# A change to a kernel

A Trainium2 kernel in raw Bass. Each change is traced through the code before it is run; then its result is given, and at the end why.

## The inputs

From the reference program:

~~~python
kernel_name = 'mk_gnn_ffn_d1_gnn_r8_c554b6'
~~~

The reference program's inputs, by name, type and shape:

~~~text
x: float32 [1250, 768]
src: int32 [20000]
dst: int32 [20000]
L0_gnn_Wsrc: float32 [2, 768, 768]
L0_gnn_bsrc: float32 [2, 768]
L0_gnn_Wdst: float32 [2, 768, 768]
L0_gnn_bdst: float32 [2, 768]
L0_gnn_attn: float32 [2, 8, 96]
L0_gnn_ln_w: float32 [2, 768]
L0_gnn_ln_b: float32 [2, 768]
L0_gnn_on_w: float32 [768]
L0_gnn_on_b: float32 [768]
L0_ffn_ln1_w: float32 [768]
L0_ffn_ln1_b: float32 [768]
L0_ffn_ln2_w: float32 [768]
L0_ffn_ln2_b: float32 [768]
L0_ffn_attn_qkv_w: float32 [768, 2304]
L0_ffn_attn_qkv_b: float32 [2304]
L0_ffn_attn_proj_w: float32 [768, 768]
L0_ffn_attn_proj_b: float32 [768]
L0_ffn_w_g: float32 [768, 8]
L0_ffn_exp_fc_w: float32 [8, 768, 3072]
L0_ffn_exp_fc_b: float32 [8, 1, 3072]
L0_ffn_exp_proj_w: float32 [8, 3072, 768]
L0_ffn_exp_proj_b: float32 [8, 1, 768]
~~~

## The kernel

This version passes the check below. Parts that the changes do not touch are left out, as marked.

~~~python
from contextlib import ExitStack
import concourse.bass as bass
from concourse import mybir
ALU = mybir.AluOpType
ACT = mybir.ActivationFunctionType
AX = mybir.AxisListType
F32 = mybir.dt.float32
F32R = mybir.dt.float32r
BF16 = mybir.dt.bfloat16
I32 = mybir.dt.int32
U32 = mybir.dt.uint32
N, D = 1250, 768
P, NT = 125, 10
KC = D // 128
# ... lines 15 to 21 stand in the diff
CH = 16
CE = E // CH
NH, HD = 12, 64
PAIRS = NH // 2
NX, F = 8, 4 * D
CAP = 390
SLOTS = NX * CAP
FG = 12
FJ = F // 128 // FG
ROWS = [(0, 128), (128, 128), (256, 128), (384, 6)]
# ... lines 32 to 36 left out
def past(t, n):
    return not isinstance(t, int) or t >= n
class Chain:
    def __init__(self, eng, sem, base=0):
        self.eng, self.sem, self.base, self.n = eng, sem, base, 0
    def do(self, ins):
        ins.then_inc(self.sem, 1)
        self.n += 1
    def wait(self):
        self.eng.wait_ge(self.sem, self.base + self.n)
# ... lines 47 to 49 left out
def laps(eng, n, body):
    body(0)
    with eng.Fori(1, n) as i:
        body(i)
def build(nc, a, out):
    with ExitStack() as top:
        def sb(name, shape, dt=F32, ctx=top):
            return ctx.enter_context(nc.sbuf_tensor(name, shape, dt))
        def ps(name, shape, ctx, dt=F32):
            return ctx.enter_context(nc.psum_tensor(name, shape, dt))
        live = []
        def sem(name):
            live.append(nc.alloc_semaphore(name=name))
            return live[-1]
# ... lines 64 to 73 left out
        hs_dram = dram("hs_dram", (N, DX))
        hd_dram = dram("hd_dram", (N, DX))
        logit_dram = dram("logit_dram", (GH, ETP * EP))
# ... lines 77 to 89 left out
        lanes = sb("lanes", [128, P], F32, edge)
        src_item = sb("src_item", [128, ITEMS], I32, edge)
        dst_idx = sb("dst_idx", [128, ETP], I32, edge)
        dst_rel = sb("dst_rel", [128, ITEMS], F32, edge)
# ... lines 94 to 98 left out
        def layer_norm(ch, source, dest, temps, w=None, b=None):
# ... lines 100 to 107 left out
            nc.vector.tensor_scalar(rstd[:, :], mv[:, :, 1], LN_EPS, None, ALU.add).then_inc(var_ready, 1)
# ... lines 109 to 124 left out
        def norm_temps(ctx, name):
            return (sb(f"{name}_stats", [P, NT, 12], F32, ctx), sb(f"{name}_mv", [P, NT, 2], F32, ctx),
                    sb(f"{name}_rstd", [P, NT], F32, ctx), sem(f"{name}_var_ready"), sem(f"{name}_std_ready"))
        def turn_pe(pe, source, bank, turned, taken):
            k = 0
            for c in range(KC):
                for t0, n in GROUPS:
                    if k >= len(bank):
                        pe.wait_ge(taken, k - len(bank) + 1)
                    for t in range(n):
                        ins = nc.tensor.transpose(bank[k % len(bank)][:, t * P:t * P + P],
                                                  source[:, t0 + t, c * 128:c * 128 + 128], ident[0:P, 0:P])
                    ins.then_inc(turned, 1)
                    k += 1
        def turn_act(act, dest, bank, turned, taken):
            k = 0
            for c in range(KC):
                for t0, n in GROUPS:
                    act.wait_ge(turned, k + 1)
                    nc.scalar.copy(dest[:, c, t0 * P:(t0 + n) * P], bank[k % len(bank)][:, 0:n * P]).then_inc(taken, 1)
                    k += 1
        TURNS = KC * len(GROUPS)
        with ExitStack() as ctx:
# ... lines 148 to 169 left out
            x_in, src_in, dst_in, dc_in = sem("x_in"), sem("src_in"), sem("dst_in"), sem("dc_in")
            padded, consts, iota_done = sem("padded"), sem("consts"), sem("iota_done")
            v0, src_turned, dst_turned = sem("v0"), sem("src_turned"), sem("dst_turned")
            floats, dst_f_ready, first_ready, below_ready, cut_ready = (
                sem("floats"), sem("dst_f_ready"), sem("first_ready"), sem("below_ready"), sem("cut_ready"))
            pair_ready, pair_out, pair_in, zeroed = sem("pair_ready"), sem("pair_out"), sem("pair_in"), sem("zeroed")
            full = ET - 1 - 128
            with nc.Block() as block:
                @block.sync
                def _(sp):
                    sp.dma_start(x[:, :, :], rows(a["x"])).then_inc(x_in, 16)
                    sp.wait_ge(padded, 2)
                    for name, ra, rb, s in (("src", rows_a, rows_b, src_in), ("dst", drows_a, drows_b, dst_in)):
                        v = a[name]
                        sp.dma_start(ra[:, :], v[0:128 * EP].rearrange("(t e) -> t e", e=EP)).then_inc(s, 16)
# ... lines 185 to 196 left out
                def _(act):
                    act.wait_ge(consts, 3)
                    act.dma_start(slot_in[0:SLOTS, :].rearrange("(p r) d -> p r d", p=120),
                                  zero[:, :].unsqueeze(1).to_broadcast([120, SLOTS // 120, D])).then_inc(zeroed, 16)
# ... lines 201 to 231 left out
                def _(dve):
# ... lines 233 to 275 left out
                    dve.wait_ge(dc_in, 16 * GH)
# ... lines 277 to 284 left out
                    dve.sem_inc(pair_ready, 1)
# ... lines 286 to 293 left out
        with nc.Fori(0, L) as l:
            with ExitStack() as ctx:
# ... lines 296 to 302 left out
                w_in, b_in, turned, taken = sem("w_in"), sem("b_in"), sem("turned"), sem("taken")
                lin_done, v1 = sem("lin_done"), sem("v1_")
                stored = [sem(f"stored{k}_") for k in range(2)]
                PER = 3
                with nc.Block() as block:
                    @block.sync
                    def _(sp):
# ... lines 310 to 312 left out
                        for k, name in enumerate(("bsrc", "bdst")):
                            sp.dma_start(bias[:, k, :], spread(a[f"L0_gnn_{name}"][bass.ds(l, 1)].rearrange("a d -> (a d)"), P)).then_inc(b_in, 16)
                        sp.dma_start(att[:, :], spread(a["L0_gnn_attn"][bass.ds(l, 1)].rearrange("a h d -> (a h d)"), P)
                                     ).then_inc(b_in, 16)
                        for t in range(NT):
                            for k, table in enumerate((hs_dram, hd_dram)):
                                sp.wait_ge(v1, PER * (2 * t + k + 1) + 1)
                                sp.dma_start(table[t * P:t * P + P, :], rowx[k][:, :]).then_inc(stored[k], 16)
# ... lines 321 to 323 left out
                    def _(pe):
# ... lines 325 to 327 left out
                        for m in range(2 * NT):
# ... lines 329 to 331 left out
                            for half in range(2):
                                for c in range(KC):
                                    ins = nc.tensor.matmul(bank[2 * (m % 4) + half][0:P, 0:384],
                                                           hT[:, c, t * P:t * P + P],
                                                           w[k][:, c, 384 * half:384 * half + 384],
                                                           start=(c == 0), stop=(c == KC - 1))
                            ins.then_inc(lin_done, 1)
# ... lines 339 to 342 left out
                    def _(dve):
                        ch = Chain(dve, v1)
                        dve.wait_ge(b_in, 48)
                        ch.link(nc.vector.tensor_scalar(att[:, :], att[:, :], SLOPE, None, ALU.mult))
                        for m in range(2 * NT):
                            t, k = m // 2, m % 2
                            r = rowx[k]
                            dve.wait_ge(lin_done, m + 1)
                            if t:
                                dve.wait_ge(stored[k], 16 * t)
                            nc.vector.tensor_tensor(r[:, 0:384], bank[2 * (m % 4)][0:P, 0:384], bias[:, k, 0:384],
                                                    ALU.add)
                            ch.link(nc.vector.tensor_tensor(r[:, 384:D], bank[2 * (m % 4) + 1][0:P, 0:384],
                                                            bias[:, k, 384:D], ALU.add))
                            ch.link(nc.vector.tensor_tensor(prod[:, :], r[:, 0:D], att[:, :], ALU.mult))
                            ch.link(nc.vector.tensor_reduce(r[:, D:DX], prod[:, :].rearrange("p (h d) -> p h d", h=GH),
# ... lines 359 to 376 stand in the diff
                picked, handed = sem("picked"), sem("handed")
                got = [sem(f"got{k}_") for k in range(R)]
                z_ready, z_turned, relu_done, l_done, l_taken, l_out = (
                    sem("z_ready"), sem("z_turned"), sem("relu_done"), sem("l_done"),
                    sem("l_taken"), sem("l_out"))
                with nc.Block() as block:
                    @block.sync
                    def _(sp):
                        sp.dma_start(arow[:, :], a["L0_gnn_attn"][bass.ds(l, 1)].rearrange("a h d -> (a h d)")
# ... lines 386 to 395 stand in the diff
                        pool.wait_ge(mask0, 1)
                        nc.gpsimd.affine_select(out=a8[:, :, :], in_=a8[:, :, :], compare_op=ALU.is_ge, fill=0.0, base=0,
                                                pattern=[[128, KC], [-GD, GH]], channel_multiplier=1).then_inc(mask0, 1)
                        pool.wait_ge(mask0, 2)
                        nc.gpsimd.affine_select(out=a8[:, :, :], in_=a8[:, :, :], compare_op=ALU.is_ge, fill=0.0,
# ... lines 401 to 419 stand in the diff
                        dve.wait_ge(a_turned, 1)
                        nc.vector.tensor_copy(acol[:, :], ap_[:, 0:KC]).then_inc(v2, 1)
                        dve.wait_ge(v2, 1)
                        dve.wait_ge(mask0, 3)
# ... lines 424 to 442 stand in the diff
                        nc.tensor.transpose(ap_[:, 0:KC], arow[:, :], ident[0:KC, 0:KC]).then_inc(a_turned, 1)
                        pe.wait_ge(a8_ready, 1)
                        def turn(t, j):
                            pe.wait_ge(z_ready, t + 1)
                            if past(t, 2):
                                pe.wait_ge(relu_done, t - 1)
                            for c in range(KC):
                                ins = nc.tensor.transpose(zt[j % 2][:, c * 128:c * 128 + 128],
                                                          gs[:, j, c * 128:c * 128 + 128], ident[:, :])
# ... lines 452 to 460 stand in the diff
                            nc.tensor.matmul(at, gs[:, j, D:DX], ident[:, :], start=False, stop=True
                                             ).then_inc(l_done, 1)
                        def lap(i):
                            for j in range(R):
                                turn(R * i + j, j)
                                if j:
                                    logits(R * i + j - 1, i, j - 1)
                            logits(R * i + R - 1, i, R - 1)
                        laps(pe, LAPS, lap)
                    @block.scalar
                    def _(act):
                        def lap(i):
                            for j in range(R):
                                t = R * i + j
                                act.wait_ge(z_turned, t + 1)
                                if past(t, 2):
                                    act.wait_ge(l_done, t - 1)
                                nc.scalar.activation(rz[:, j % 2, 0:512], zt[j % 2][:, 0:512], ACT.Relu)
                                nc.scalar.activation(rz[:, j % 2, 512:D], zt[j % 2][:, 512:D], ACT.Relu
                                                     ).then_inc(relu_done, 1)
                        laps(act, LAPS, lap)
                end_stage()
            with ExitStack() as ctx:
# ... lines 484 to 493 left out
                lt_in, v3, ends_ready, ends_out, ends_in, tops_ready, tops_out, tops_in = (
                    sem(n) for n in ("lt_in", "v3_", "ends_ready", "ends_out", "ends_in", "tops_ready",
                                          "tops_out", "tops_in"))
                less_ready, ex_ready, ex_out, blank_ready = (
                    sem("less_ready"), sem("ex_ready"), sem("ex_out"), sem("blank_ready"))
                with nc.Block() as block:
                    @block.sync
                    def _(sp):
                        for g in range(GH):
                            sp.dma_start(lt[g * CH:g * CH + CH, :],
                                         logit_dram[g, 0:E].rearrange("(c e) -> c e", e=CE)).then_inc(lt_in, 16)
# ... lines 505 to 507 left out
                        sp.dma_start(ends8[:, :], pair_dram.rearrange("(h c) k -> h (c k)", h=GH)).then_inc(ends_in, 16)
                        sp.wait_ge(tops_ready, 1)
                        sp.dma_start(top_dram.rearrange("(h c) k -> h (c k)", h=GH), fwd8[:, :]).then_inc(tops_out, 16)
# ... lines 511 to 518 left out
                        sp.wait_ge(ex_out, 16 * (GH + 1))
# ... lines 520 to 524 left out
                    def _(dve):
                        ch = Chain(dve, v3)
                        nc.vector.memset(blank[:, :], 0.0).then_inc(blank_ready, 1)
                        dve.wait_ge(lt_in, 16 * GH)
                        ch.do(nc.vector.tensor_tensor_scan(fwd[:, :], change[:, 0:CE], lt[:, :], -BIG, ALU.add, ALU.max))
                        ch.do(nc.vector.tensor_tensor_scan(bwd[:, ::-1], change[:, CE:0:-1], lt[:, ::-1], -BIG,
                                                           ALU.add, ALU.max))
# ... lines 532 to 536 left out
                        dve.sem_inc(ends_ready, 1)
                        dve.wait_ge(ends_in, 16)
                        ch.do(nc.vector.tensor_tensor_scan(fwd8[:, :], change2[:, 0:2 * CH], ends8[:, :], -BIG,
                                                           ALU.add, ALU.max))
                        ch.do(nc.vector.tensor_tensor_scan(bwd8[:, ::-1], change2[:, 2 * CH:0:-1], ends8[:, ::-1], -BIG,
                                                           ALU.add, ALU.max))
                        ch.wait()
                        nc.vector.tensor_tensor(fwd8[:, :], fwd8[:, :], bwd8[:, :], ALU.max).then_inc(tops_ready, 1)
                        dve.wait_ge(tops_in, 16)
                        for k, e in enumerate((0, CE - 1)):
                            ch.link(nc.vector.tensor_scalar(pen[:, :], dstc[:, :], dstc[:, e:e + 1], -BIG,
                                                            ALU.not_equal, ALU.mult))
                            ch.link(nc.vector.scalar_tensor_tensor(out=fwd[:, :], in0=pen[:, :], scalar=tops[:, k:k + 1],
                                                                   in1=fwd[:, :], op0=ALU.add, op1=ALU.max))
                        ch.link(nc.vector.tensor_tensor(fwd[:, :], lt[:, :], fwd[:, :], ALU.subtract))
# ... lines 552 to 559 stand in the diff
                cur = sb("curb", [128, R], I32, ctx)
                oh = sb("oh", [128, R, P], F32, ctx)
                exr = sb("exr", [GH, 2, Q * EP], F32, ctx)
                exT = sb("exT", [128, ITEMS, GH], F32, ctx)
                sinv = sb("sinv", [P, NT, GH], F32, ctx)
                neg = sb("neg", [P, 2, D], F32, ctx)
# ... lines 566 to 579 stand in the diff
                        sp.dma_start(lnw[:, :], spread(a["L0_gnn_ln_w"][bass.ds(l, 1)].rearrange("a d -> (a d)"), P)).then_inc(ln_in, 16)
                        sp.dma_start(lnb[:, :], spread(a["L0_gnn_ln_b"][bass.ds(l, 1)].rearrange("a d -> (a d)"), P)).then_inc(ln_in, 16)
                        for q in range(4):
                            if q >= 2:
                                sp.wait_ge(ex_turned, q - 1)
                            sp.dma_start(exr[:, q % 2, :], ex_dram[:, q * Q * EP:(q + 1) * Q * EP]
                                         ).then_inc(ex_in[q % 2], 16)
                    @block.gpsimd
                    def _(pool):
                        def lap(i):
                            for j in range(R):
                                t = R * i + j
                                if past(t, R):
                                    pool.wait_ge(summed, t - R + 1)
                                nc.gpsimd.tensor_copy(cur[:, j:j + 1], src_item[:, bass.ds(t, 1)]).then_inc(picked, 1)
                                pool.wait_ge(picked, t + 1)
                                pool.sem_inc(handed, 1)
                                nc.gpsimd.indirect_dma_start(
# ... lines 598 to 627 stand in the diff
                        root(act, temps)
                    @block.vector
                    def _(dve):
                        ch = Chain(dve, v4)
                        ch.do(nc.vector.memset(acc[:, :, :], 0.0))
                        ch.do(nc.vector.memset(exT[:, ETP + NT - 1:, :], 0.0))
# ... lines 634 to 663 stand in the diff
                                weigh(t, i, j)
                                if past(t, 1):
                                    add(t - 1, (j - 1) % R)
                        laps(dve, LAPS, lap)
                        add(ITEMS - 1, R - 1)
                        dve.wait_ge(added, ITEMS)
                        ch = Chain(dve, v5)
                        ch.link(nc.vector.tensor_scalar(sinv[:, :, :], acc[:, :, D:DX], 1e-30, None, ALU.max))
                        ch.link(nc.vector.reciprocal(sinv[:, :, :], sinv[:, :, :]))
                        for t in range(NT):
                            o3 = acc[:, t, 0:D].rearrange("p (h d) -> p h d", h=GH)
                            ch.do(nc.vector.tensor_tensor(o3, o3, sinv[:, t, :].unsqueeze(2).to_broadcast([P, GH, GD]),
                                                          ALU.mult))
                        ch.wait()
                        def elu_tail(t):
                            dve.wait_ge(exp_done, t + 1)
                            ch.link(nc.vector.scalar_tensor_tensor(out=acc[:, t, 0:D], in0=acc[:, t, 0:D], scalar=0.0,
                                                                   in1=neg[:, t % 2, :], op0=ALU.max, op1=ALU.add))
                            ch.do(nc.vector.scalar_tensor_tensor(out=h[:, t, :], in0=acc[:, t, 0:D], scalar=-1.0,
                                                                 in1=h[:, t, :], op0=ALU.add, op1=ALU.add))
                        for t in range(NT):
                            nc.vector.tensor_scalar(neg[:, t % 2, :], acc[:, t, 0:D], 0.0, None, ALU.min
                                                    ).then_inc(neg_ready, 1)
# ... lines 687 to 694 left out
        with ExitStack() as ctx:
# ... lines 696 to 699 left out
            on_in, v6 = sem("on_in"), sem("v6")
# ... lines 701 to 719 left out
        with ExitStack() as ctx:
# ... lines 721 to 736 left out
            part = sb("part", [P, 2, 3], F32, ctx)
# ... lines 738 to 741 left out
            S = [ps(f"S{k}_", [128, 3, 512], ctx) for k in range(2)]
            O = [ps(f"O{k}_", [128, 512], ctx) for k in range(2)]
            banks = [S[k][:, b, :] for k in range(2) for b in range(3)]
            (ln1_in, v7, normed, turned, taken, brow_in, b_turned, b_taken, bv_in, masks, w_in, qk_done, v_done,
             qk_taken, v_taken, s_done, low_ready, p_ready, p_turned, pt_act, pt_dve, o_done, o_taken, v8) = (
                sem(n) for n in ("ln1_in", "v7", "t_normed", "t_turned", "t_taken", "brow_in", "b_turned",
# ... lines 748 to 757 left out
            with nc.Block() as block:
                @block.sync
                def _(sp):
# ... lines 761 to 765 left out
                    def lap(i):
                        if past(i, 1):
                            sp.wait_ge(v_done, 3 * i)
                        for k in range(3):
                            sp.dma_start(wp[:, :, k, :], qkv_w[:, :, k, bass.ds(i * 128, 128)]).then_inc(w_in, 16)
# ... lines 771 to 781 left out
                def _(pe):
# ... lines 783 to 797 left out
                    def lap(i):
                        pe.wait_ge(w_in, 48 * (i + 1))
                        for k in range(2):
                            for b, (s, m) in enumerate(CHUNKS):
                                for c in range(KC):
                                    ins = nc.tensor.matmul(S[k][:, b, 0:m], wp[:, c, k, :], tT[:, c, s:s + m],
                                                           start=(c == 0), stop=(c == KC - 1))
                            ins.then_inc(qk_done, 1)
                        pe.wait_ge(qk_taken, 6 * i + 3)
                        for b, (t0, m) in enumerate(GROUPS):
                            for t in range(m):
                                for c in range(KC):
                                    ins = nc.tensor.matmul(S[0][0:P, b, t * 128:t * 128 + 128],
                                                           tT[:, c, (t0 + t) * P:(t0 + t) * P + P], wp[:, c, 2, :],
                                                           start=(c == 0), stop=(c == KC - 1))
                            ins.then_inc(v_done, 1)
# ... lines 814 to 816 left out
                        for n in range(IT + 1):
# ... lines 818 to 822 left out
                            if n < IT:
                                pe.wait_ge(p_ready, IT * i + n + 1)
                                for b, m in groups(n):
                                    for t in range(m):
                                        ins = nc.tensor.transpose(
# ... lines 828 to 830 left out
                            if n >= 1:
# ... lines 832 to 837 left out
                                for t in range(qi + 1):
                                    ins = nc.tensor.matmul(O[m % 2][0:P, 0:HD],
# ... lines 840 to 845 left out
                def _(act):
# ... lines 847 to 849 left out
                    def lap(i):
                        for k, to in enumerate((qT, kT)):
                            act.wait_ge(qk_done, 2 * i + k + 1)
                            for b, (s, m) in enumerate(CHUNKS):
                                nc.scalar.activation(to[:, s:s + m], S[k][:, b, 0:m], ACT.Identity,
                                                     bias=bcol[:, bass.ds(i + k * KC, 1)]).then_inc(qk_taken, 1)
                        for n in range(IT + 1):
                            if n < IT:
                                act.wait_ge(low_ready, IT * i + n + 1)
                                if n >= 2 or past(i, 1):
                                    act.wait_ge(p_turned, IT * i + n - 1)
                                    act.wait_ge(pt_dve, IT * i + n - 1)
                                for b, m in groups(n):
                                    ins = nc.scalar.activation(prob[:, n % 2, 4 * b * P:(4 * b + m) * P],
                                                               S[n % 2][0:P, b, 0:m * P], ACT.Exp,
                                                               bias=low[:, n % 2:n % 2 + 1], scale=HD ** -0.5,
                                                               accum_out=part[:, n % 2, b:b + 1])
                                ins.then_inc(p_ready, 1)
                            if n >= 1:
                                m = n - 1
                                act.wait_ge(p_turned, IT * i + m + 1)
                                if m >= 2 or past(i, 1):
                                    act.wait_ge(o_done, IT * i + m - 1)
                                k = groups(m)[0][1] * P
                                nc.scalar.copy(pT[:, m % 2, 0, 0:k], S[m % 2][0:P, 0, 0:k]).then_inc(pt_act, 1)
                    laps(act, PAIRS, lap)
                @block.vector
                def _(dve):
# ... lines 878 to 884 left out
                    def lap(i):
# ... lines 886 to 926 left out
        with ExitStack() as ctx:
# ... lines 928 to 935 left out
            wo_in, b_in, turned, taken, done, v9 = (
                sem(n) for n in ("wo_in", "bo_in", "o_turned", "oT_taken", "proj_done", "v9"))
            with nc.Block() as block:
# ... lines 939 to 946 left out
                def _(pe):
# ... lines 948 to 950 left out
                    for t in range(NT):
                        if t >= 4:
                            pe.wait_ge(v9, 3 * (t - 4) + 1)
                        for k in range(2):
                            for c in range(KC):
                                ins = nc.tensor.matmul(bank[2 * (t % 4) + k][0:P, 0:384], oT[:, c, t * P:t * P + P],
# ... lines 957 to 978 left out
        with ExitStack() as ctx:
# ... lines 980 to 986 left out
            which = sb("which", [P, NT, NX], U32, ctx)
# ... lines 988 to 990 left out
            hot = sb("hot", [P, 2, NT, NX], F32, ctx)
# ... lines 992 to 1001 left out
            turned, taken, wg_in, made, lg_done, gap_ready, exp_done, hot_ready, counted, v10, slots_ready, sent = (
                sem(n) for n in ("u_turned", "uT_taken", "wg_in", "made", "lg_done", "gap_ready", "gap_exp",
                                 "hot_ready", "counted", "v10", "slots_ready", "sent"))
            with nc.Block() as block:
# ... lines 1006 to 1009 left out
                def _(pool):
# ... lines 1011 to 1019 left out
                    for k in range(2):
                        for t in range(NT):
                            b = k * NT + t
                            nc.gpsimd.indirect_dma_start(
                                out=slot_in, in_=o[:, t, :], in_offset=None,
                                out_offset=bass.IndirectOffsetOnAxis(ap=slot_write[:, b:b + 1], axis=0)
# ... lines 1026 to 1028 left out
                def _(pe):
# ... lines 1030 to 1032 left out
                    for t in range(NT):
                        for c in range(KC):
                            ins = nc.tensor.matmul(lg_p[0:P, t * NX:t * NX + NX], uT[:, c, t * P:t * P + P],
# ... lines 1036 to 1101 left out
        with ExitStack() as ctx:
# ... lines 1103 to 1145 left out
            with nc.Block() as block:
                @block.sync
                def _(sp):
# ... lines 1149 to 1153 left out
                    def lap(e):
                        for g in range(FG):
                            if g >= R or past(e, 1):
                                sp.wait_ge(wf_split, FG * e + g - R + 1)
                            sp.dma_start(wf[:, g % R, :, :], fc_w[:, bass.ds(e * KC, KC), g * FW:(g + 1) * FW]
                                         ).then_inc(wf_in[g % R], 16)
                            if g >= R or past(e, 1):
                                sp.wait_ge(wj_split, FG * e + g - R + 1)
                            sp.dma_start(wj[:, g % R, :, :], pj_w[:, bass.ds(e * TILES + g * FJ, FJ), :]
                                         ).then_inc(wj_in[g % R], 16)
# ... lines 1164 to 1189 left out
                def _(pe):
# ... lines 1191 to 1196 left out
                    def product(bank, weights, moving, start, stop):
                        for k, (p, q) in enumerate(((0, 0), (0, 1), (1, 0))):
                            ins = nc.tensor.matmul(bank, weights[p], moving[q], start=(start and k == 0),
                                                   stop=(stop and k == 2))
                        return ins
                    def turn_in(e, c, bank):
                        pe.wait_ge(xs_in, 32 * (e + 1))
                        for s0, n in ROWS:
                            ins = nc.tensor.transpose(bank[:, s0:s0 + n],
# ... lines 1206 to 1208 left out
                    def turn_out(i, bank):
                        s0, n = ROWS[i // 2]
                        for c in range(3):
                            ins = nc.tensor.transpose(bank[0:n, c * 128:c * 128 + 128],
                                                      yT[:, 3 * (i % 2) + c, s0:s0 + n], ident[:, :])
                        ins.then_inc(y_turned, 1)
                    def lap(e, last):
# ... lines 1216 to 1227 left out
                        def up(g):
                            pe.wait_ge(wf_split, FG * e + g + 1)
                            for j in range(FJ):
                                bank = claim()
                                for c in range(KC):
                                    ins = product(bank[:, 0:CAP],
# ... lines 1234 to 1236 left out
                        def down(g, turns):
# ... lines 1238 to 1241 left out
                            for j in range(FJ):
                                for c in range(KC):
                                    ins = product(accu[c][:, 0:CAP],
# ... lines 1245 to 1273 left out
                def _(act):
                    act.wait_ge(bias_taken, 3)
                    def lap(e, last):
                        def high_fc(g):
                            act.wait_ge(wf_in[g % R], 16 * (FG // R * e + g // R + 1))
                            if g >= 2 or past(e, 1):
                                act.wait_ge(up_done, TILES * e + (g - 1) * FJ)
                            nc.scalar.activation(wf_part[0][:, g % 2, :, :], wf[:, g % R, :, :], ACT.Copy
                                                 ).then_inc(wf_high, 1)
                        if not past(e, 1):
                            high_fc(0)
                        for g in range(FG):
                            if not (last and g == FG - 1):
                                high_fc(g + 1)
                            act.wait_ge(wj_in[g % R], 16 * (FG // R * e + g // R + 1))
                            if g >= 2 or past(e, 1):
                                act.wait_ge(pj_done, FG * e + g - 1)
                            nc.scalar.activation(wj_part[0][:, g % 2, :, :], wj[:, g % R, :, :], ACT.Copy
                                                 ).then_inc(wj_high, 1)
                            for j in range(FJ):
                                i = g * FJ + j
                                act.wait_ge(up_done, TILES * e + i + 1)
                                if i >= 2 or past(e, 1):
                                    act.wait_ge(hid_split, TILES * e + i - 1)
                                nc.scalar.activation(hid[:, i % 2, :], ring[i % 2][:, 0:CAP], ACT.Gelu,
                                                     bias=fb[:, bass.ds(e * TILES + i, 1)]).then_inc(up_taken, 1)
                    expert_laps(act, lap)
                @block.vector
                def _(dve):
# ... lines 1303 to 1324 left out
                    def lap(e, last):
                        def low_fc(g):
                            dve.wait_ge(wf_high, FG * e + g + 1)
                            low(wf_part[1][:, g % 2, :, :], wf[:, g % R, :, :], wf_part[0][:, g % 2, :, :]
                                ).then_inc(wf_split, 1)
                        if not past(e, 1):
                            low_fc(0)
                        for g in range(FG):
                            if not (last and g == FG - 1):
                                low_fc(g + 1)
                            dve.wait_ge(wj_high, FG * e + g + 1)
                            low(wj_part[1][:, g % 2, :, :], wj[:, g % R, :, :], wj_part[0][:, g % 2, :, :]
                                ).then_inc(wj_split, 1)
                            if g == 0 and past(e, 1):
                                take_sums(e - 1)
                            for j in range(FJ):
                                i = g * FJ + j
                                dve.wait_ge(up_taken, TILES * e + i + 1)
                                if j == 0 and (g >= 2 or past(e, 1)):
                                    dve.wait_ge(pj_done, FG * e + g - 1)
                                nc.vector.tensor_copy(hid_part[0][:, g % 2, j, :], hid[:, i % 2, :]
                                                      ).then_inc(hid_high, 1)
                                dve.wait_ge(hid_high, TILES * e + i + 1)
                                low(hid_part[1][:, g % 2, j, :], hid[:, i % 2, :], hid_part[0][:, g % 2, j, :]
                                    ).then_inc(hid_split, 1)
                            if g in (1, 2) and past(e, 1):
                                if g == 1 and past(e, 2):
                                    dve.wait_ge(stored, 32 * (e - 1))
                                for i in range((g - 1) * YU // 2, g * YU // 2):
                                    take_rows(e - 1, i)
                        if not last:
                            for c in range(KC):
                                split_slots(e + 1, c)
# ... lines 1358 to 1365 left out
        with ExitStack() as ctx:
            got_row = sb("got_row", [P, 4, 2, D], F32, ctx)
            got = [sem(f"got_row{k}") for k in range(4)]
            v11, summed, stored = sem("v11"), sem("out_summed"), sem("out_stored")
            with nc.Block() as block:
                @block.gpsimd
                def _(pool):
                    for t in range(NT):
                        if t >= 4:
                            pool.wait_ge(summed, t - 3)
                        for k in range(2):
                            nc.gpsimd.indirect_dma_start(
                                out=got_row[:, t % 4, k, :], out_offset=None, in_=slot_out,
                                in_offset=bass.IndirectOffsetOnAxis(
# ... lines 1380 to 1418 left out
~~~

## The check

Each version is built for the chip and then run in the instruction-level simulator with its race detector on. The run must end, and the outputs must be finite and agree with the reference within bounds. A version can fail by a data race, a semaphore race, a deadlock, NaN or inf, wrong values, a read of memory that it has not written, or a refusal by the build. The simulator fills memory that was never written with NaN and refuses most reads of bytes that still belong to an earlier tile.

## Change 1, to the kernel above

~~~diff
--- before.py
+++ after.py
@@ -15,7 +15,7 @@
 E, EP = 20000, 128
 ET = -(-E // EP)
 ETP = 160
-ITEMS = 172
+ITEMS = 174
 GH, GD = 8, D // 8
 DX = D + GH
 L = 2
@@ -359,18 +359,19 @@
                                                             AX.X, ALU.add))
                 end_stage()
             with ExitStack() as ctx:
-                R = 4
+                R = 8
+                HALF = R // 2
                 LAPS = ETP // R
                 gs = sb("gs", [128, R, DX], F32, ctx)
                 gd = sb("gd", [128, R, DX], F32, ctx)
-                cur = sb("cur", [128, R, 2], I32, ctx)
+                cur = sb("cur", [128, 2, R], I32, ctx)
                 rz = sb("rz", [128, 2, D], F32, ctx)
                 acol = sb("acol", [128, KC], F32, ctx)
                 arow = sb("arow", [KC, 128], F32, ctx)
                 a8 = sb("a8", [128, KC, GH], F32, ctx)
-                lg = sb("lg", [GH, R * EP], F32, ctx)
+                lg = sb("lg", [GH, 2, HALF * EP], F32, ctx)
                 zt = [ps(f"zt{k}_", [128, 1024], ctx) for k in range(2)]
-                lp = ps("lp", [128, 512], ctx)
+                lp = [ps(f"lp{k}_", [128, HALF * EP], ctx) for k in range(2)]
                 ap_ = ps("ap_", [128, 512], ctx)
                 a_in, a_turned, mask0, a8_ready, v2 = (sem("a_in"), sem("a_turned"), sem("mask0_"),
                                                        sem("a8_ready"), sem("v2_"))
@@ -386,10 +387,12 @@
                                      .rearrange("(c p) -> c p", p=128)).then_inc(a_in, 16)
                         sp.sem_inc(l_out, 16)
                         def lap(i):
-                            sp.wait_ge(l_taken, i + 1)
-                            sp.dma_start(logit_dram[:, bass.ds(i * (R * EP), R * EP)], lg[:, :]).then_inc(l_out, 16)
+                            for half in range(2):
+                                sp.wait_ge(l_taken, 2 * i + half + 1)
+                                sp.dma_start(logit_dram[:, bass.ds(i * (R * EP) + half * (HALF * EP), HALF * EP)],
+                                             lg[:, half, :]).then_inc(l_out, 16)
                         laps(sp, LAPS, lap)
-                        sp.wait_ge(l_out, 16 * (LAPS + 1))
+                        sp.wait_ge(l_out, 16 * (2 * LAPS + 1))
                     @block.gpsimd
                     def _(pool):
                         nc.gpsimd.memset(a8[:, :, :], 1.0 - SLOPE).then_inc(mask0, 1)
@@ -401,19 +404,23 @@
                                                 base=GD - 1, pattern=[[-128, KC], [GD, GH]], channel_multiplier=-1
                                                 ).then_inc(mask0, 1)
                         def lap(i):
-                            for j in range(R):
-                                t = R * i + j
-                                if past(t, R):
-                                    pool.wait_ge(l_done, t - R + 1)
-                                nc.gpsimd.tensor_copy(cur[:, j, 0:1], src_item[:, bass.ds(t, 1)]).then_inc(picked, 1)
-                                nc.gpsimd.tensor_copy(cur[:, j, 1:2], dst_idx[:, bass.ds(t, 1)]).then_inc(picked, 1)
-                                pool.wait_ge(picked, 2 * t + 2)
-                                pool.sem_inc(handed, 1)
-                                for k, (g, table) in enumerate(((gs, hs_dram), (gd, hd_dram))):
-                                    nc.gpsimd.indirect_dma_start(
-                                        out=g[:, j, :], out_offset=None, in_=table,
-                                        in_offset=bass.IndirectOffsetOnAxis(ap=cur[:, j, k:k + 1], axis=0)
-                                    ).then_inc(got[j], 16)
+                            for half in range(2):
+                                t0 = R * i + half * HALF
+                                if past(i, 1):
+                                    pool.wait_ge(z_ready, t0 - R + HALF)
+                                at = slice(half * HALF, half * HALF + HALF)
+                                nc.gpsimd.tensor_copy(cur[:, 0, at], src_item[:, bass.ds(t0, HALF)]).then_inc(picked, 1)
+                                nc.gpsimd.tensor_copy(cur[:, 1, at], dst_idx[:, bass.ds(t0, HALF)]).then_inc(picked, 1)
+                                pool.wait_ge(picked, 4 * i + 2 * half + 2)
+                                for j in range(half * HALF, half * HALF + HALF):
+                                    if past(i, 1):
+                                        pool.wait_ge(l_done, R * i + j - R + 1)
+                                    pool.sem_inc(handed, 1)
+                                    for k, (g, table) in enumerate(((gs, hs_dram), (gd, hd_dram))):
+                                        nc.gpsimd.indirect_dma_start(
+                                            out=g[:, j, :], out_offset=None, in_=table,
+                                            in_offset=bass.IndirectOffsetOnAxis(ap=cur[:, k, j:j + 1], axis=0)
+                                        ).then_inc(got[j], 16)
                         laps(pool, LAPS, lap)
                     @block.vector
                     def _(dve):
@@ -424,19 +431,21 @@
                         nc.vector.tensor_tensor(a8[:, :, :], a8[:, :, :],
                                                 acol[:, :].unsqueeze(2).to_broadcast([128, KC, GH]), ALU.mult
                                                 ).then_inc(a8_ready, 1)
-                        def take(laps_done):
-                            dve.wait_ge(l_done, R * laps_done)
-                            dve.wait_ge(l_out, 16 * laps_done)
-                            nc.vector.tensor_copy(lg[:, :], lp[0:GH, 0:R * EP]).then_inc(l_taken, 1)
+                        def take(done, half):
+                            dve.wait_ge(l_done, HALF * done)
+                            dve.wait_ge(l_out, 16 * (done - 1))
+                            nc.vector.tensor_copy(lg[:, half, :], lp[half][0:GH, :]).then_inc(l_taken, 1)
                         def lap(i):
                             for j in range(R):
                                 dve.wait_ge(got[j], 32 * (i + 1))
                                 nc.vector.tensor_tensor(gs[:, j, :], gs[:, j, :], gd[:, j, :], ALU.add
                                                         ).then_inc(z_ready, 1)
-                                if j == 1 and past(i, 1):
-                                    take(i)
+                                if j == 2 and past(i, 1):
+                                    take(2 * i, 1)
+                                if j == 2 + HALF:
+                                    take(2 * i + 1, 0)
                         laps(dve, LAPS, lap)
-                        take(LAPS)
+                        take(2 * LAPS, 1)
                     @block.tensor
                     def _(pe):
                         pe.wait_ge(a_in, 16)
@@ -452,9 +461,9 @@
                             ins.then_inc(z_turned, 1)
                         def logits(t, i, j):
                             pe.wait_ge(relu_done, t + 1)
-                            if j == 0 and past(i, 1):
-                                pe.wait_ge(l_taken, i)
-                            at = lp[0:GH, j * EP:j * EP + EP]
+                            if j % HALF == 0 and past(i, 1):
+                                pe.wait_ge(l_taken, 2 * i + j // HALF - 1)
+                            at = lp[j // HALF][0:GH, j % HALF * EP:j % HALF * EP + EP]
                             for c in range(KC):
                                 nc.tensor.matmul(at, a8[:, c, :], rz[:, j % 2, c * 128:c * 128 + 128],
                                                  start=(c == 0), stop=False)
@@ -552,8 +561,10 @@
                         dve.sem_inc(less_ready, 1)
                 end_stage()
             with ExitStack() as ctx:
-                R = 4
+                R = 6
                 LAPS = ITEMS // R
+                ACT_HEADS = 2
+                DVE_HEADS = GH - ACT_HEADS
                 Q = ETP // 4
                 acc = sb("acc", [P, NT, DX], F32, ctx)
                 gr = sb("gr", [128, R, DX], F32, ctx)
@@ -566,14 +577,17 @@
                 lnw = sb("lnw", [P, D], F32, ctx)
                 lnb = sb("lnb", [P, D], F32, ctx)
                 temps = norm_temps(ctx, "lng")
-                sums = [ps(f"sums{k}_", [128, 2, 512], ctx) for k in range(R)]
+                SUMS = R // 2
+                sums = [ps(f"sums{k}_", [128, 2, 512], ctx) for k in range(SUMS)]
+                turned_ex = [sums[0][:, 0, :], sums[0][:, 1, :], sums[1][:, 0, :], sums[1][:, 1, :]]
                 ex_in = [sem(f"ex_in{k}_") for k in range(2)]
                 ln_in, ex_turned, ex_taken, v4, v5 = (sem(n) for n in ("ln_in", "ex_turned", "ex_taken", "v4_",
                                                                             "v5_"))
                 picked, handed = sem("picked2_"), sem("handed2_")
                 got = [sem(f"got2{k}_") for k in range(R)]
-                weighed, summed, added, neg_ready, exp_done = (
-                    sem(n) for n in ("weighed", "summed", "added", "neg_ready", "exp_done"))
+                weighed, weighed_act, hot, summed, added, neg_ready, exp_done, exT_ready = (
+                    sem(n) for n in ("weighed", "weighed_act", "hot_item", "summed", "added", "neg_ready", "exp_done",
+                                     "exT_ready"))
                 with nc.Block() as block:
                     @block.sync
                     def _(sp):
@@ -598,30 +612,47 @@
                                     out=gr[:, j, :], out_offset=None, in_=hs_dram,
                                     in_offset=bass.IndirectOffsetOnAxis(ap=cur[:, j:j + 1], axis=0)
                                 ).then_inc(got[j], 16)
+                                nc.gpsimd.tensor_scalar(oh[:, j, :], lanes[:, :], dst_rel[:, bass.ds(t, 1)], None,
+                                                        ALU.is_equal).then_inc(hot, 1)
                         laps(pool, LAPS, lap)
                     @block.tensor
                     def _(pe):
                         for q in range(4):
                             pe.wait_ge(ex_in[q % 2], 16 * (q // 2 + 1))
                             for t in range(Q):
-                                ins = nc.tensor.transpose(sums[q][:, 0, t * GH:t * GH + GH],
+                                ins = nc.tensor.transpose(turned_ex[q][:, t * GH:t * GH + GH],
                                                           exr[:, q % 2, t * EP:t * EP + EP], ident[0:GH, 0:GH])
                             ins.then_inc(ex_turned, 1)
                         pe.wait_ge(ex_taken, 4)
                         def lap(i):
                             for j in range(R):
                                 t = R * i + j
-                                pe.wait_ge(weighed, 3 * t + 3)
-                                if past(t, R):
-                                    pe.wait_ge(added, t - R + 1)
+                                pe.wait_ge(weighed, t + 1)
+                                pe.wait_ge(weighed_act, t + 1)
+                                pe.wait_ge(hot, t + 1)
+                                if past(t, SUMS):
+                                    pe.wait_ge(added, t - SUMS + 1)
                                 for k in range(2):
-                                    ins = nc.tensor.matmul(sums[j][0:P, k, 0:DX // 2], oh[:, j, :],
+                                    ins = nc.tensor.matmul(sums[j % SUMS][0:P, k, 0:DX // 2], oh[:, j, :],
                                                            gr[:, j, k * (DX // 2):(k + 1) * (DX // 2)],
                                                            start=True, stop=True)
                                 ins.then_inc(summed, 1)
                         laps(pe, LAPS, lap)
                     @block.scalar
                     def _(act):
+                        act.wait_ge(exT_ready, 1)
+                        def lap(i):
+                            for j in range(R):
+                                t = R * i + j
+                                act.wait_ge(got[j], 16 * (i + 1))
+                                for g in range(DVE_HEADS, GH):
+                                    part = gr[:, j, g * GD:(g + 1) * GD]
+                                    nc.scalar.activation(part, part, ACT.Copy,
+                                                         scale=exT[:, bass.ds(t, 1), g:g + 1]
+                                                         .rearrange("p a h -> p (a h)"))
+                                nc.scalar.copy(gr[:, j, D:DX], exT[:, bass.ds(t, 1), :].rearrange("p a h -> p (a h)")
+                                               ).then_inc(weighed_act, 1)
+                        laps(act, LAPS, lap)
                         for t in range(NT):
                             act.wait_ge(neg_ready, t + 1)
                             nc.scalar.activation(neg[:, t % 2, :], neg[:, t % 2, :], ACT.Exp).then_inc(exp_done, 1)
@@ -634,30 +665,28 @@
                         for q in range(4):
                             dve.wait_ge(ex_turned, q + 1)
                             nc.vector.tensor_copy(exT[:, q * Q:(q + 1) * Q, :],
-                                                  sums[q][:, 0, 0:Q * GH].rearrange("p (t h) -> p t h", h=GH)
+                                                  turned_ex[q][:, 0:Q * GH].rearrange("p (t h) -> p t h", h=GH)
                                                   ).then_inc(ex_taken, 1)
                         dve.wait_ge(ex_taken, 4)
                         for k in range(NT - 1):
                             t = nc.vector.value_load(cut_tile[0:1, k:k + 1], min_val=0, max_val=ETP - 1)
                             ch.do(nc.vector.tensor_copy(exT[:, ETP + k:ETP + k + 1, :], exT[:, bass.ds(t, 1), :]))
                         ch.wait()
+                        dve.sem_inc(exT_ready, 1)
                         def weigh(t, i, j):
-                            e = exT[:, bass.ds(t, 1), :]
+                            e = exT[:, bass.ds(t, 1), 0:DVE_HEADS]
                             dve.wait_ge(got[j], 16 * (i + 1))
-                            g3 = gr[:, j, 0:D].rearrange("p (h d) -> p h d", h=GH)
+                            g3 = gr[:, j, 0:DVE_HEADS * GD].rearrange("p (h d) -> p h d", h=DVE_HEADS)
                             nc.vector.tensor_tensor(
-                                g3, g3, e.rearrange("p a h -> p h a").to_broadcast([128, GH, GD]), ALU.mult
+                                g3, g3, e.rearrange("p a h -> p h a").to_broadcast([128, DVE_HEADS, GD]), ALU.mult
                             ).then_inc(weighed, 1)
-                            nc.vector.tensor_copy(gr[:, j, D:DX], e.rearrange("p a h -> p (a h)")).then_inc(weighed, 1)
-                            nc.vector.tensor_scalar(oh[:, j, :], lanes[:, :], dst_rel[:, bass.ds(t, 1)], None,
-                                                    ALU.is_equal).then_inc(weighed, 1)
                         def add(t, j):
                             w = nc.vector.value_load(win[0:1, bass.ds(t, 1)], min_val=0, max_val=NT - 1)
                             dve.wait_ge(summed, t + 1)
                             if past(t, 1):
                                 dve.wait_ge(added, t)
                             to = acc[:, bass.ds(w, 1), :].rearrange("p a (k n) -> p (a k) n", k=2)
-                            nc.vector.tensor_tensor(to, to, sums[j][0:P, :, 0:DX // 2], ALU.add).then_inc(added, 1)
+                            nc.vector.tensor_tensor(to, to, sums[j % SUMS][0:P, :, 0:DX // 2], ALU.add).then_inc(added, 1)
                         def lap(i):
                             for j in range(R):
                                 t = R * i + j
~~~

### Trace

1. Hunks in order.
 - `ITEMS` 172 to 174 sizes `src_item`, `dst_rel` and `exT`.
 - Logit stage: `R` 4 to 8, `HALF` 4; `gs`, `gd`, `cur` resized; `lg` becomes `[GH, 2, 512]`; `lp` becomes two PSUM tensors.
 - Sync: two stores a lap, all on `l_out`.
 - Pool: index copies by half, with a new `z_ready` wait.
 - Vector: `take(done, half)`, twice a lap.
 - Tensor: `logits` waits on `l_taken` per half.
 - Gather stage: `R` 4 to 6, three `sums`, `turned_ex`, new semaphores; the one-hot goes to Pool, two heads and the weight column go to Scalar.

2. `ITEMS`. Used items are 160 + 9 = 169; 174 = 29 * 6, so `LAPS` is 29 with nothing left over. Is the tail of `exT` written? `memset(exT[:, ETP + NT - 1:, :], 0.0)` covers 169 to 173. The fill of `src_item` and `dst_rel` is in left-out lines, so nothing is decided there.

3. PSUM of the logit stage. Each `zt` is 4096 B, two banks, four in all; each `lp` is 512 fp32, one bank; `ap_` is one. That makes seven of eight. `gs` and `gd` grow to 8 * 776 * 4 = 24832 B each; the total cannot be formed.

4. Pool, logit stage. Lap 0 half 0: t0 = 0, `picked` wait 2; half 1 waits 4; lap 1 waits 6 and 8, which matches four copies a lap. Can `cur` be overwritten under a gather? Lap 1 half 0 waits `z_ready` >= 8 - 8 + 4 = 4, so Vector has passed `got[0..3]` at 32 and those gathers are complete. Half 1 waits for 8. For `gs[:, j]`, lap 1 j = 0 waits `l_done` >= 1: item 0 has been transposed and multiplied, and `gd` was read before that. Lap 19, j = 7 waits for 152, item 151, the previous user of slot 7. The slots hold. Each `got[j]` has one pair of gathers in flight, and 32 is its full count.

5. Tensor and `lp`. In lap 1, j = 0 waits `l_taken` >= 1, the take of `lp[0]` in lap 0. At j = 4 it waits for 2, the take of `lp[1]`. In lap 19 the values are 37 and 38. Bank conflict? `take(2, 1)` reads `lp[1]` while Tensor writes `lp[0]`, a different bank; the Trainium skill's PSUM page says different banks run clean. Each half is read only after `l_done` 4, 8, 12, so its group is finished.

6. Deadlock. At j = 6 of lap 0, Vector has raised `z_ready` to 7 and waits `l_done` >= 4. `logits(3)` follows `turn(4)`, which needs `z_ready` 5. At j = 2 of lap 1 the wait is for 8; item 7's logits end Tensor's lap 0 and need only `z_ready` 8. Pool never waits on `l_taken`. The last `take(40, 1)` waits `l_done` 160. No cycle.

7. `lg` and `l_out`. Sync starts with `sp.sem_inc(l_out, 16)`, then for each half waits `l_taken` and issues `dma_start(... lg[:, half, :]).then_inc(l_out, 16)` with no wait between stores. Vector does `dve.wait_ge(l_out, 16 * (done - 1))`.
 - done = 1: waits 0; `lg[:, 0]` is fresh.
 - done = 2: waits 16, the initial increment; `lg[:, 1]` is fresh.
 - done = 3: waits 32 and rewrites `lg[:, 0]`. The intended meaning is 16 initial plus 16 from store 1.

 Can store 2 be in flight by then? Take 2 was at j = 2 of lap 1 and take 3 is at j = 6 of that lap. Sync may issue store 2 as soon as `l_taken` is 2; store 1 need not have finished, since nothing on Sync waits for it. So `l_out` can be 16 + x + y with x from store 1 and y from store 2, and 32 is met with x below 16.

8. Does the shared Sync queue close it? The Trainium skill's DMA page says that completion is not FIFO per issuing engine, and that two DMAs in flight on one semaphore can let a wait pass before the earlier has landed; it advises one semaphore per in-flight slot. Does another wait order store 1 before take 3? In its laps, Vector's other waits are `got`, `l_done` and its own order. `l_done` 12 depends on Tensor's `l_taken` wait, which Vector itself raised. Pool's gathers do not read `logit_dram`. Nothing else reports store 1's end. The old code waited `16 * laps_done`, the total of every increment then issued, with one store in flight. Here the wait is one store short of that total. At done = 21 it waits 320, while stores 19 and 20 can both be counting; done = 40 waits 624 over stores 38 and 39. The question stays open in every trip from done = 3. The consequence is a rewrite of `lg[:, half]` under a store's read as well.

9. Gather stage, PSUM: three `sums` of two banks make six. `turned_ex` uses banks 0 to 3, 320 fp32 each; Vector copies q = 0 while Tensor writes q = 1 in another bank. `ex_taken` 4 frees them before the laps.

10. Weights. GD = 96. Vector multiplies columns 0 to 575, Scalar 576 to 767 in two in-place activations, then copies 768 to 775: disjoint. Does Scalar see a finished `exT`? `dve.sem_inc(exT_ready, 1)` follows `ch.wait()` and the `ex_taken` wait. Scalar waits `got[j]` >= 16 * (i + 1), its full count. The three Scalar instructions share one increment on the last; the skill calls that queue strict FIFO. The `[128, 1]` scale operand is legal.

11. One-hot on Pool: SBUF operands only. `oh[:, j]` is rewritten after `summed` >= t - 5, the end of item t - 6's matmuls in that slot. Tensor waits `hot` >= t + 1. For `sums`, item 3 waits `added` >= 1, item 0; item 173 waits 171. Vector runs `weigh(t)` then `add(t - 1)`, so no cycle forms, and `add(173, 5)` uses bank pair 2, as Tensor did.

12. Weighing. The gather stage closes on its printed lines, and so do slots, banks and waits of the logit stage except `l_out`. There, `dve.wait_ge(l_out, 16 * (done - 1))` can be met by increments of two unordered stores; this structure is present whatever the timing, while an actual overwrite needs a slow store. The semaphore race is therefore expected to be reported first, ahead of the data race on `lg` that follows from it. The remaining doubt is whether the detector treats stores of one queue as ordered; the passing code's separate `stored[k]`, `got[k]` and `ex_in[k]` semaphores suggest that it does not.

Verdict before the run: it fails with a semaphore race (chance of passing: 17 in 100).

### Result

The version failed with a semaphore race.

~~~text
SemaphoreRace: DVE (I-1376) waits for semaphore $120 l_out >= 32, which can be met by SP (I-1095) (incremented it to 32) and also by SP (I-1097) (incremented it to 48): on hardware the wait may pass after either.
~~~

## Trying a fix

Steps 7 and 8 found it: the DVE wait `l_out` >= 32 in `take` at done = 3 counts SP's first store (I-1095, to 32), yet the unordered second (I-1097, to 48) can meet it. Each half of `lg` needs its own store semaphore, which keeps the double buffering.

~~~diff
--- before.py
+++ after.py
@@ -380,5 +380,5 @@
                 z_ready, z_turned, relu_done, l_done, l_taken, l_out = (
                     sem("z_ready"), sem("z_turned"), sem("relu_done"), sem("l_done"),
-                    sem("l_taken"), sem("l_out"))
+                    sem("l_taken"), [sem(f"l_out{k}_") for k in range(2)])
                 with nc.Block() as block:
                     @block.sync
@@ -386,12 +386,14 @@
                         sp.dma_start(arow[:, :], a["L0_gnn_attn"][bass.ds(l, 1)].rearrange("a h d -> (a h d)")
                                      .rearrange("(c p) -> c p", p=128)).then_inc(a_in, 16)
-                        sp.sem_inc(l_out, 16)
+                        for half in range(2):
+                            sp.sem_inc(l_out[half], 16)
                         def lap(i):
                             for half in range(2):
                                 sp.wait_ge(l_taken, 2 * i + half + 1)
                                 sp.dma_start(logit_dram[:, bass.ds(i * (R * EP) + half * (HALF * EP), HALF * EP)],
-                                             lg[:, half, :]).then_inc(l_out, 16)
+                                             lg[:, half, :]).then_inc(l_out[half], 16)
                         laps(sp, LAPS, lap)
-                        sp.wait_ge(l_out, 16 * (2 * LAPS + 1))
+                        for half in range(2):
+                            sp.wait_ge(l_out[half], 16 * (LAPS + 1))
                     @block.gpsimd
                     def _(pool):
@@ -433,6 +435,6 @@
                                                 ).then_inc(a8_ready, 1)
                         def take(done, half):
-                            dve.wait_ge(l_done, HALF * done)
-                            dve.wait_ge(l_out, 16 * (done - 1))
+                            dve.wait_ge(l_done, R * done - HALF * (1 - half))
+                            dve.wait_ge(l_out[half], 16 * done)
                             nc.vector.tensor_copy(lg[:, half, :], lp[half][0:GH, :]).then_inc(l_taken, 1)
                         def lap(i):
@@ -442,9 +444,9 @@
                                                         ).then_inc(z_ready, 1)
                                 if j == 2 and past(i, 1):
-                                    take(2 * i, 1)
+                                    take(i, 1)
                                 if j == 2 + HALF:
-                                    take(2 * i + 1, 0)
+                                    take(i + 1, 0)
                         laps(dve, LAPS, lap)
-                        take(2 * LAPS, 1)
+                        take(LAPS, 1)
                     @block.tensor
                     def _(pe):
~~~

Now `done` counts laps. Each `take` waits for the initial 16 plus all done - 1 earlier stores of its half; the next store of that half follows its `l_taken`, so no uncounted increment can meet the wait. The `l_done` values stay 4, 8, 12 up to 160, and each final wait is 16 * 21. One more semaphore is a small risk; left-out fills for `ITEMS` 174, SBUF space and the unrun gather stage weigh more. Chance of passing: 83 in 100.

The patched version passed the check.

The run confirms that no other reported fault remained behind this one in the check; the patched version was not run on a chip. The patch cures the fault and keeps both halves of `lg` in use. It gives up no overlap. "Each half of `lg` needs its own store semaphore" is too strong: one `l_out` with `take` waiting `16 * done` would serve too, at the price of that overlap. No hunk was tested alone.

## Why change 1 failed

The rule is from the DMA page of the Trainium skill: stores in flight together on one semaphore do not show which has landed. Before the change `take` waited for the full total, `16 * laps_done`, with one store outstanding.

A chip could be harmed too. The page says HWDGE posts the unused engines' increments at once; with 8 partitions, k = 8 if the patterns are carried as written, so 16 + 8 + 8 = 32 with no data landed.

The trace in hindsight. Step 7 decided it, with the right pair: "32 is met with x below 16". Step 8 added the DMA page's rule and the total that the older code waited for. Recounted, both hold: 320 at done = 21 and 624 at done = 40 are each one store short of the total issued. The message settles step 12's doubt: the detector does not take these stores of one queue as ordered. Step 2 left the fill of `src_item` and `dst_rel` open, and step 3 the SBUF total; the patched version passed with both as changed, and with the gather stage of steps 9 to 11.

To carry over. When several DMAs share one semaphore, as here after a buffer was split into halves with a store each, look at every increment that a wait does not count. It is safe if it is ordered after the wait, or after the increments that the wait counts. If it is ordered after neither, the wait does not prove that the earlier DMA landed.
